# A change to a kernel

A Trainium2 kernel in raw Bass. Each change is traced through the code before it is run; then its result is given, and at the end why.

## The inputs

From the reference program:

~~~python
kernel_name = 'mk_prb_d1_jaxref_r4_10bb3b'
~~~

The reference program's inputs, by name, type and shape:

~~~text
L0_attn_x: float32 [1, 4096, 256]
L0_attn_W_in: float32 [256, 768]
L0_attn_b_in: float32 [768]
L0_attn_k0: float32 [1, 256, 128]
L0_attn_k1: float32 [1, 256, 128]
L0_attn_gamma: float32 [256]
L0_attn_beta: float32 [256]
L0_attn_W_out: float32 [256, 256]
L0_attn_b_out: float32 [256]
L0_ffn_w_gate: int32 [768, 256]
L0_ffn_w_up: int32 [768, 256]
L0_ffn_w_down: int32 [256, 768]
~~~

## The kernel

This version passes the check below. Parts that the changes do not touch are left out, as marked.

~~~python
import math
from contextlib import ExitStack
import concourse.bass as bass
from concourse import mybir
P = 128
ALU = mybir.AluOpType
ACT = mybir.ActivationFunctionType
F32 = mybir.dt.float32
F16 = mybir.dt.float16
BF16 = mybir.dt.bfloat16
I32 = mybir.dt.int32
U32 = mybir.dt.uint32
AX = mybir.AxisListType
def hyena_ffn_kernel(nc, x, W_in, b_in, k0, k1, gamma, beta, W_out, b_out, w_gate, w_up, w_down, out):
    T, D = x.shape[1], x.shape[2]
    K = k0.shape[2]
    H = w_gate.shape[0]
    NB = T // P
    KD = D // P
    HB = H // P
    CG = 16
    CH = CG // 2
    NG = D // CG
    CR = 32
    NR = D // CR
# ... lines 26 to 46 stand in the diff
    def step_of(p, late, early):
        return min(b for b in range(LAST) if blocks_by(b, late, early) > p)
# ... lines 49 to 52 left out
    CHUNK = 512
    TPC = CHUNK // P
# ... lines 55 to 62 stand in the diff
    TINY = 1e-30
    EXPONENT = 0x7F800000
    XN_MAX = 16.0
    TOP = 2.0 ** 15
# ... lines 67 to 72 stand in the diff
    taps_seq = nc.dram_tensor("taps_seq", [2 * PER_V + K], F16, kind="Internal").ap()
    with ExitStack() as ctx:
        def sb(name, shape, dt=F32):
            return ctx.enter_context(nc.sbuf_tensor(name, shape, dt))
# ... lines 77 to 81 left out
        xT = sb("xT", [P, 4, T], F16)
        x1y2 = sb("x1y2", [P, D, NB])
        bands = sb("bands", [P, 2, CG, 2, W], F16)
# ... lines 85 to 92 stand in the diff
        hhl = sb("hhl", [P, 3, 2, CHUNK], F16)
        ybuf = sb("ybuf", [P, 4 * D])
        bias = sb("bias", [P, 3 * D])
        bout = sb("bout", [P, D])
        ident32 = sb("ident32", [P, P])
        stats = sb("stats", [P, 8, 6])
        mv = sb("mv", [P, NB, 2])
        lns = sb("lns", [P, 8, NB])
# ... lines 101 to 103 left out
        ones = sb("ones", [P, P])
        pmw = sb("pmw", [P, P])
        dgm = sb("dgm", [P, P])
# ... lines 107 to 111 left out
        ymax = sb("ymax", [P, NG, NB])
        gb_row = dgm[0:2 * KD, :]
        r1, r2, r1p, nmr, ls0, r2r = (lns[:, i, :] for i in range(6))
# ... lines 115 to 121 stand in the diff
            assert at[name] <= flat.shape[1]
            return flat[:, at[name] - n:at[name]]
        band_flat = [bands[:, v, :, :, :].rearrange("p c e w -> p (c e w)").bitcast(F32) for v in range(2)]
        vx_flat = [vx[:, s, :, :, :].rearrange("p i c b -> p (i c b)") for s in range(2)]
        vhl_flat = [vhl[:, s, :, :, :].rearrange("p e c b -> p (e c b)").bitcast(F32) for s in range(2)]
        hhl_flat = hhl[:, :, :, :].rearrange("p r e t -> p (r e t)").bitcast(F32)
# ... lines 128 to 139 stand in the diff
        ones16 = borrow("hh", hhl_flat, P // 2).bitcast(BF16)
        xr = sb("xr", [P, 4, 4, P], F16)
        conv_lo = xr[:, :, :, :].rearrange("p r i t -> p (r i t)").bitcast(F32)[:, 0:2 * CH * NB].rearrange("p (h c b) -> p h c b", h=2, b=NB)
# ... lines 143 to 148 left out
        x_bank = [bank_g, bank_u, bank_d[1]]
        w_bank = bank_d[0]
# ... lines 151 to 153 left out
        x_loaded = [sem(f"x_loaded{i}") for i in range(NBATCH)]
        win_loaded, gb_loaded, bin_loaded, bout_loaded = sem("win_loaded"), sem("gb_loaded"), sem("bin_loaded"), sem("bout_loaded")
        k_loaded, wout_loaded, int_loaded = sem("k_loaded"), sem("wout_loaded"), [sem(f"int_loaded{i}") for i in range(3)]
# ... lines 157 to 160 left out
        scl_ready, wgs_ready, wqh_ready, wql_ready, bias_ready = (
            sem("scl_ready"), [sem(f"wgs_ready{k}") for k in range(2)], sem("wqh_ready"), [sem(f"wql_ready{k}") for k in range(2)],
            sem("bias_ready"))
        kscale_ready, kpad_ready, kpad_stored = sem("kscale_ready"), sem("kpad_ready"), sem("kpad_stored")
        sdg_mm, sdg_ready = sem("sdg_mm"), sem("sdg_ready")
        half_stats, stats_ready, r_ready, r2_ready, r2r_ready = (
            sem("half_stats"), sem("stats_ready"), sem("r_ready"), sem("r2_ready"), sem("r2r_ready"))
# ... lines 168 to 170 left out
        pm_ready, pm_tp, rm_ready, max_mm = sem("pm_ready"), sem("pm_tp"), sem("rm_ready"), sem("max_mm")
        ffn_consts = sem("ffn_consts")
        flag_ready, sc_ready, unit_tp, unit_h, unit_l = sem("flag_ready"), sem("sc_ready"), sem("unit_tp"), sem("unit_h"), sem("unit_l")
        proj_mm, proj_ev, vx_ready, vh_ready, vl_ready = (
            sem("proj_mm"), sem("proj_ev"), sem("vx_ready"), sem("vh_ready"), sem("vl_ready"))
        res_ready, bout_added = sem("res_ready"), sem("bout_added")
# ... lines 177 to 184 left out
        st_ready, ysc_ready, y_tp, yh_ready, yl_ready, out_mm, out_ready = (
            sem("st_ready"), sem("ysc_ready"), sem("y_tp"), sem("yh_ready"), sem("yl_ready"), sem("out_mm"), sem("out_ready"))
        out_stored = sem("out_stored")
        def c(i, n=1):
            return cst[:, i:i + n]
        C_MAX, C_REC, C_POW, C_SC = 0, 3, 6, 9
        C_GS, C_HS, C_FS, C_T = 12, 13, 14, 15
        C_OP, C_OM, C_OS = 16, 17, 18
        def col(ap, i):
            return ap[:, i:i + 1]
        def pair_src(q):
# ... lines 196 to 209 stand in the diff
            return max(m for m in range(NBATCH) if CUTS[m] <= b)
        def banks_of(G):
            return None if G >= NG - 2 else NPB * (G // 2 + 1) + 2 * (G % 2)
        block = ctx.enter_context(nc.Block())
        @block.sync
        def _(sp):
            def load_x(m):
                s = slice(CUTS[m], CUTS[m + 1])
                sp.dma_start(res[:, s, :], x_v[:, s, :]).then_inc(x_loaded[m], 16)
            load_x(0)
            sp.dma_start(win[:, :, :], W_in.rearrange("(k p) n -> p k n", p=P)).then_inc(win_loaded, 16)
# ... lines 221 to 227 left out
            sp.dma_start(bout[:, :], bass.AP(b_out.tensor, b_out.offset, [[0, P], [1, D]])).then_inc(bout_loaded, 16)
            sp.dma_start(wout[:, :, :], W_out.rearrange("(k p) n -> p k n", p=P)).then_inc(wout_loaded, 16)
            sp.wait_ge(kpad_ready, 2)
            for h in range(KD):
                for v in range(2):
                    dst = bass.AP(taps_seq.tensor, taps_seq.offset + v * PER_V + h * P * 2 * W, [[2 * W, P], [1, 2 * W]])
                    sp.dma_start(dst, kpd[:, h, v, :, :].rearrange("p e w -> p (e w)")).then_inc(kpad_stored, 16)
            tail = bass.AP(taps_seq.tensor, taps_seq.offset + 2 * PER_V, [[K, 1], [1, K]])
            sp.dma_start(tail, kpd[0:1, 0, 0, 0, 0:K]).then_inc(kpad_stored, 16)
            sp.wait_ge(kpad_stored, 16 * 5)
            for G in range(NG):
                for v in range(2):
                    for h in range(2):
                        if G == 0 and v == 0:
# ... lines 242 to 250 stand in the diff
            SB = 4
            for i in range(NB // SB):
                sp.wait_ge(out_ready, SB * i + SB)
                sp.dma_start(out_v[:, SB * i:SB * (i + 1), :], res[:, SB * i:SB * (i + 1), :]).then_inc(out_stored, 16)
            sp.wait_ge(out_stored, 16 * (NB // SB))
        @block.tensor
        def _(pe):
            def mm(o, w, m, start, stop):
                return nc.tensor.matmul(o, w, m, start=start, stop=stop, skip_group_check=True)
            pe.wait_ge(consts_ready, 1)
            pe.wait_ge(gb_loaded, 32)
            nc.tensor.transpose(w_bank[:, 0:2 * KD], gb_row[:, :], ident32[0:2 * KD, 0:2 * KD]).then_inc(gb_tp, 1)
            pe.wait_ge(wsq_ready, 2)
            for i in range(2):
                for k in range(KD):
                    last = mm(bank_c[i][:, 0:half], ones16, wsq[:, k, i * half:(i + 1) * half], k == 0, k == KD - 1)
            last.then_inc(norm_mm, 1)
            def transpose_x(b):
# ... lines 269 to 277 stand in the diff
                last.then_inc(x_tp, 1)
# ... lines 279 to 297 left out
            def project(n, b):
# ... lines 299 to 301 left out
                for e, f in ((0, 0), (1, 0), (0, 1)):
                    for k in range(KD):
                        w = wq[:, f, k, :].rearrange("p (i c) -> p i c", i=3)[:, 0:3:2, r * CR:(r + 1) * CR]
                        last = mm(o, xT[:, 2 * e + k, b * P:(b + 1) * P], w, i == 0, i == 5)
# ... lines 306 to 320 stand in the diff
                        last = nc.tensor.transpose(pair_bank(q)[:, (2 * k + r) * P:(2 * k + r + 1) * P], src[:, r, k * P:(k + 1) * P], ident32[:, :])
                last.then_inc(unit_tp, 1)
            def beta_weights(part):
# ... lines 324 to 329 left out
                if k == 0 and i > 0:
                    pe.wait_ge(bias_ready, i)
# ... lines 332 to 340 left out
            def first_stage(b):
                if b < NB:
                    transpose_x(b)
                if b in BETA:
                    beta_weights(BETA.index(b))
                if b == SDG - 1:
                    scale_columns()
                if b == min(V_AT[0], X_AT[0]):
# ... lines 349 to 361 stand in the diff
                    if p > min(b, NB - 1) - 3:
                        pe.wait_ge(xl_ready, p + 1)
                    last = project(p // PB, p)
                    if p % PB == PB - 1:
# ... lines 366 to 379 stand in the diff
                        pe.wait_ge(free, n)
                    steps = [(e, f, k) for e, f in terms for k in range(KD)]
# ... lines 382 to 388 stand in the diff
                    down_part(n - 2, i - 8, general)
            def down_part(n, i, general):
                h = n % HB
                if i == 0:
                    pe.wait_ge(hh_ready, n + 1)
                    pe.wait_ge(hl_ready, n + 1)
                    if h == 0 and n > 0:
                        pe.wait_ge(folded, 2 * (n // HB))
                terms = [(0, 0), (1, 0)] + ([(0, 1)] if general else [])
                t = i // 2
# ... lines 399 to 405 stand in the diff
            def ffn_step(n, general):
                for i in range(16):
# ... lines 408 to 413 stand in the diff
                for i in range(8):
                    conv_channel(G, v, 2 * i)
                    conv_channel(G, v, 2 * i + 1)
# ... lines 417 to 424 stand in the diff
                            pe.wait_ge(proj_ev, m - 1)
                        last = project(m, PB * (m % NPB) + i % PB)
                        if i % PB == PB - 1:
                            last.then_inc(proj_mm, 1)
                    ffn_part(n, i, general)
            def conv_channel(G, v, i):
                r, g = divmod(G, 2)
                if i % CH == 0:
                    pe.wait_ge(band_loaded[v][i // CH], 16 * (G + 1))
# ... lines 434 to 446 left out
                src = vhl[:, r % 2, :, g * CG + i, :] if v == 0 else y1hl[:, :, i, :]
# ... lines 448 to 456 left out
            def find_wo_max():
                pe.wait_ge(proj_ev, NPB * NR - 1)
                pe.wait_ge(wo_max, 1)
                nc.tensor.transpose(bank_p[0][:, 0:P], pmw[:, :], ident32[:, :]).then_inc(wo_tp, 1)
# ... lines 461 to 487 stand in the diff
                    down_part(STEPS - 2, i, general)
                pe.wait_ge(wo_ready, 1)
                pe.wait_ge(y2_ready, 2 * NG)
# ... lines 491 to 505 left out
            def project_out(b):
# ... lines 507 to 510 left out
                elif b >= 2:
                    pe.wait_ge(folded, 2 * NCHUNK - 3 + b)
                o = o_bank[b % 4][:, 0:D]
                n = 0
                for e, f in ((0, 0), (1, 0), (0, 1)):
                    for k in range(KD):
# ... lines 517 to 524 stand in the diff
                body(False)
# ... lines 526 to 528 left out
        def _(act):
# ... lines 530 to 532 left out
            ):
                act.dma_start(dst, src).then_inc(s, 16)
# ... lines 535 to 560 left out
            def evict_x1(j):
                act.wait_ge(x1_mm, 2 * j + 2)
                for b in (2 * j, 2 * j + 1):
                    act.wait_ge(r2r_ready, batch_of(b) + 1)
# ... lines 565 to 571 left out
            def round_pair(q):
                if q == 0:
                    act.wait_ge(sc_ready, 1)
# ... lines 575 to 580 stand in the diff
                if b == WHI + 1:
# ... lines 582 to 592 left out
                        reverse_x(p)
# ... lines 594 to 604 stand in the diff
                nc.scalar.activation(sgh[:, n % 2, :], bank_g[:, :], ACT.Silu, scale=c(C_GS)).then_inc(sg_ready, 1)
            def round_h(n):
                act.wait_ge(h_ready, n + 1)
                if n >= 3:
                    act.wait_ge(down_mm, n - 2)
                nc.scalar.copy(hhl[:, n % 3, 0, :], sgh[:, n % 2, :]).then_inc(hh_ready, 1)
# ... lines 611 to 616 left out
            def round_y1(G, h):
                chans = slice(h * CH, (h + 1) * CH)
                act.wait_ge(y1_ready, 2 * G + h + 1)
# ... lines 620 to 633 stand in the diff
                else:
# ... lines 635 to 640 stand in the diff
                    round_y1(G, 1)
                else:
# ... lines 643 to 667 stand in the diff
                    act.wait_ge(y_tp, b - 3)
                nc.scalar.activation(ysc[:, b % 4, :], x1y2[:, :, b:b + 1].rearrange("p c o -> p (c o)"), ACT.Copy,
                                     scale=col(st[:, 0, :], b)).then_inc(ysc_ready, 1)
# ... lines 671 to 676 left out
            act.wait_ge(st_ready, 1)
# ... lines 678 to 685 left out
        def _(dve):
            chain = [0]
            def link(ins):
                chain[0] += 1
                ins.then_inc(dve_chain, 1)
                dve.wait_ge(dve_chain, chain[0])
            def power_of_two(dst, src, scale):
                link(nc.vector.tensor_scalar(dst, src, TINY, None, ALU.max))
                link(nc.vector.reciprocal(dst, dst))
                link(nc.vector.tensor_scalar(dst.bitcast(U32), dst.bitcast(U32), EXPONENT, None, ALU.bitwise_and))
                return nc.vector.tensor_scalar(dst, dst, scale, None, ALU.mult)
            def block_stats(first, last):
                for b in range(first, last):
                    if b in CUTS:
                        dve.wait_ge(x_loaded[batch_of(b)], 16)
                    ins = nc.vector.bn_stats(stats[:, b % 8, :], res[:, b, :])
                ins.then_inc(half_stats, 1)
            def aggregate(first, last, batches):
                dve.wait_ge(half_stats, batches)
                for b in range(first, last):
                    ins = nc.vector.bn_aggr(mv[:, b, :], stats[:, b % 8, :])
                    if b + 1 in CUTS:
                        ins.then_inc(stats_ready, 1)
            def normalise(b):
                dve.wait_ge(r_ready, batch_of(b) + 1)
                dve.wait_ge(x_tp, b - 3)
# ... lines 712 to 719 stand in the diff
            def evict_x1(j):
                dve.wait_ge(x1_mm, 2 * j + 2)
                dve.wait_ge(r2r_ready, batch_of(2 * j + 1) + 1)
# ... lines 723 to 726 left out
            def reverse_x(b):
                dve.wait_ge(xl_ready, b + 1)
                dve.wait_ge(x1_mm, b - 3)
                nc.vector.tensor_copy(xr[:, b % 4, :, ::-1], xT[:, :, b * P:(b + 1) * P]).then_inc(xrv_ready, 1)
# ... lines 731 to 737 left out
            def split_pair(q):
                dve.wait_ge(unit_h, q + 1)
                nc.vector.scalar_tensor_tensor(out=pair_dst(q, 1), in0=pair_bank(q)[:, :].rearrange("p (k t) -> p k t", k=2),
                                               scalar=pair_src(q)[1], in1=pair_dst(q, 0), op0=ALU.mult,
                                               op1=ALU.subtract).then_inc(unit_l, 1)
            def column_scales():
# ... lines 744 to 753 left out
                for k in range(KD):
                    nc.vector.scalar_tensor_tensor(out=wgm[:, k, :], in0=win[:, k, :], scalar=gb[:, 0, k:k + 1], in1=scl,
# ... lines 756 to 767 stand in the diff
                dve.wait_ge(wqh_ready, 1)
                nc.vector.tensor_tensor(wq[:, 1, 0, :], wgm[:, 0, :], wq[:, 0, 0, :], ALU.subtract).then_inc(wql_ready[0], 1)
            def input_bias(i):
                dve.wait_ge(beta_mm, i + 1)
                cols = slice(i * half, (i + 1) * half)
                nc.vector.tensor_tensor(bias[:, cols], w_bank[:, 0:half], scl[:, cols], ALU.mult).then_inc(bias_ready, 1)
            def weight_flag():
                dve.wait_ge(max_mm, 1)
                link(nc.vector.tensor_reduce(c(C_MAX, 3), w_bank[:, 0:9].rearrange("p (i t) -> p i t", t=3), AX.X, ALU.max))
                link(nc.vector.tensor_reduce(c(C_T), c(C_MAX, 3), AX.X, ALU.max))
                nc.vector.tensor_scalar(flag[:, :], c(C_T), EXACT, None, ALU.is_gt).then_inc(flag_ready, 1)
            def weight_scales():
                link(power_of_two(c(C_SC, 3), c(C_MAX, 3), TOP))
                link(nc.vector.tensor_scalar(c(C_SC, 3), c(C_SC, 3), 1.0, None, ALU.min))
                nc.vector.reciprocal(c(C_REC, 3), c(C_SC, 3)).then_inc(sc_ready, 1)
            def hidden_scale():
                dve.wait_ge(sc_ready, 1)
                nc.vector.tensor_scalar(c(C_GS), c(C_REC), 1.0 / 127.0, None, ALU.mult)
                link(nc.vector.tensor_tensor(c(C_T), c(C_MAX), c(C_MAX + 1), ALU.mult))
                link(nc.vector.tensor_tensor(c(C_T), c(C_T), c(C_SC + 1), ALU.mult))
                link(nc.vector.tensor_scalar(c(C_T), c(C_T), XN_MAX ** 4 * D / 127.0, None, ALU.mult))
                link(power_of_two(c(C_HS), c(C_T), TOP))
            def fold_scale():
                link(nc.vector.reciprocal(c(C_FS), c(C_HS)))
# ... lines 792 to 797 stand in the diff
            nc.vector.tensor_tensor(gnorm[:, 2, :], gnorm[:, 0, :], gnorm[:, 1, :], ALU.min)
# ... lines 799 to 807 left out
            for b in range(1, LAST):
# ... lines 809 to 833 left out
                if b == SDG:
                    dve.wait_ge(sdg_mm, 1)
                    nc.vector.tensor_copy(sdg[:, :], w_bank[:, 0:6]).then_inc(sdg_ready, 1)
                if b == KMAX:
                    dve.wait_ge(k_loaded, 64)
# ... lines 839 to 860 stand in the diff
                nc.vector.scalar_tensor_tensor(out=sgh[:, n % 2, :], in0=bank_u[:, :], scalar=c(C_HS), in1=sgh[:, n % 2, :],
                                               op0=ALU.mult, op1=ALU.mult).then_inc(h_ready, 1)
            def split_h(n):
                dve.wait_ge(hh_ready, n + 1)
                nc.vector.tensor_tensor(hhl[:, n % 3, 1, :], sgh[:, n % 2, :], hhl[:, n % 3, 0, :], ALU.subtract).then_inc(hl_ready, 1)
            def fold(chunk):
                dve.wait_ge(down_mm, HB * (chunk + 1))
                dve.wait_ge(bout_added, TPC * (chunk + 1))
                for a in range(2):
                    tiles = res[:, TPC * chunk + 2 * a:TPC * chunk + 2 * a + 2, :].rearrange("p b d -> p (b d)")
                    nc.vector.scalar_tensor_tensor(out=tiles, in0=bank_d[a][:, :], scalar=c(C_FS), in1=tiles,
                                                   op0=ALU.mult, op1=ALU.add).then_inc(folded, 1)
# ... lines 873 to 899 left out
            def output_maxima():
                nc.vector.tensor_reduce(pmw[:, 0:1], wout[:, :, :].rearrange("p k n -> p (k n)"), AX.X, ALU.max,
                                        apply_absolute_value=True).then_inc(wo_max, 1)
            def diagonal_of_maxima():
                dve.wait_ge(wo_tp, 1)
                link(nc.vector.tensor_reduce(c(C_T), bank_p[0][:, 0:P], AX.X, ALU.max))
                nc.vector.tensor_scalar(dgm[:, 0:4], ident32[:, 0:4], c(C_T), None, ALU.mult).then_inc(wo_rm, 1)
# ... lines 907 to 915 left out
                nc.vector.tensor_tensor(wo[:, 1, :, :], wout[:, :, :], wo[:, 0, :, :], ALU.subtract).then_inc(wo_ready, 1)
# ... lines 917 to 922 stand in the diff
                    link(token_max(G - 1))
                elif G > 0:
                    token_max(G - 1)
                add_halves(G, 0, 0)
                if G < NG - 2:
                    if n >= 0:
                        hidden(n)
                    add_halves(G, 0, 1)
# ... lines 931 to 938 stand in the diff
                    split_y1(G, 0)
                    split_y1(G, 1)
                else:
# ... lines 942 to 951 stand in the diff
                    split_h(n + 1)
                if G == NG - 8:
# ... lines 954 to 958 left out
                if G == NG - 2:
                    scale_output_weights()
# ... lines 961 to 986 stand in the diff
# ... lines 987 to 1001 left out
        def _(pool):
            chain = [0]
            def link(ins):
                chain[0] += 1
                ins.then_inc(pool_chain, 1)
                pool.wait_ge(pool_chain, chain[0])
# ... lines 1008 to 1027 left out
            def second_scales(m):
                s = slice(CUTS[m], CUTS[m + 1])
                var = mv[:, s, 1]
                half_power = minus_half[:, 0:s.stop - s.start]
                link(nc.gpsimd.tensor_tensor(ls0[:, s], var, r1[:, s], ALU.mult))
                link(nc.gpsimd.tensor_tensor(ls0[:, s], ls0[:, s], r1[:, s], ALU.mult))
                link(nc.gpsimd.tensor_scalar(ls0[:, s], ls0[:, s], EPS, None, ALU.add))
                nc.gpsimd.tensor_tensor(r2[:, s], ls0[:, s], half_power, ALU.pow).then_inc(r2_ready, 1)
# ... lines 1036 to 1038 left out
                nc.gpsimd.tensor_scalar(xn[:, b % 4, :], res[:, b, :], col(r1, b), col(nmr, b), ALU.mult, ALU.add).then_inc(xn_ready["P"], 1)
# ... lines 1040 to 1076 left out
            def residual(b):
                pool.wait_ge(xn_ready[NORM[b]], nth(NORM, b, NORM[b]))
                link(nc.gpsimd.tensor_scalar(res[:, b, :], res[:, b, :], col(r1p, b), col(nmr, b), ALU.mult, ALU.add))
                nc.gpsimd.tensor_tensor(res[:, b, :], res[:, b, :], bout[:, :], ALU.add).then_inc(bout_added, 1)
# ... lines 1081 to 1102 stand in the diff
                    round_taps()
# ... lines 1104 to 1111 left out
            pool.wait_ge(bout_loaded, 16)
# ... lines 1113 to 1120 stand in the diff
                pool.wait_ge(x1_biased, G + 1)
                nc.gpsimd.tensor_tensor(y1f[:, chans, :], y1f[:, chans, :], x1y2[:, G * CG + h * CH:G * CG + (h + 1) * CH, :],
                                        ALU.mult).then_inc(y1_ready, 1)
            def gate_2(G, h):
                r, g = divmod(G, 2)
                pool.wait_ge(c_added, 4 * G + 2 + h + 1)
                nc.gpsimd.tensor_tensor(x1y2[:, G * CG + h * CH:G * CG + (h + 1) * CH, :], y1f[:, h * CH:(h + 1) * CH, :],
                                        vx[:, r % 2, 1, g * CG + h * CH:g * CG + (h + 1) * CH, :], ALU.mult).then_inc(y2_ready, 1)
            for G in range(NG):
# ... lines 1130 to 1135 left out
                if banks_of(G) is not None:
                    add_bias(banks_of(G))
                    add_bias(banks_of(G) + 1)
                    split_v(banks_of(G))
# ... lines 1140 to 1145 stand in the diff
    import numpy as np
# ... lines 1147 to 1158 left out
~~~

## The check

Each version is built for the chip and then run in the instruction-level simulator with its race detector on. The run must end, and the outputs must be finite and agree with the reference within bounds. A version can fail by a data race, a semaphore race, a deadlock, NaN or inf, wrong values, a read of memory that it has not written, or a refusal by the build. The simulator fills memory that was never written with NaN and refuses most reads of bytes that still belong to an earlier tile.

## Change 1, to the kernel above

~~~diff
--- before.py
+++ after.py
@@ -26,21 +26,25 @@
     CUTS = (0, 4, 8, 16, 24, NB)
     V_LATE, V_EARLY = 6, 3
     X_LATE, X_EARLY = 5, 4
-    LAST = 46
-    FLIP = 3
+    LAST = 42
+    FLIPS = (6, 8, 12, 20, 28)
     NORM = "AAAAAAPAAPPPPPVPPPVPAPPPPVPPPVPP"
     REVERSE = "AAAAAVAAVAVAVAVAVVAAAAAAAAAAVVAA"
     X1 = "VAAAVAAVVVVVVVAV"
-    PAIR_AT = (22, 24, 28, 31, 35, 40, 41, 43, 44)
     STATS = {1: 1, 2: 2, 3: 1, 4: 4, 5: 1, 6: 2, 7: 1, 9: 3, 10: 2, 11: 1, 14: 4, 17: 2}
-    WHI, WLO, SDG, KMAX = 3, 3, 5, 6
+    WHI, WLO, PLO, SDG, KMAX = 3, 3, 3, 5, 6
     BETA, BIAS = (8, 9, 10, 12, 14, 16), (11, 16)
-    MAXIMA = (5, 8, 9, 10, 11, 12, 13, 14, 15)
-    FLAG = 20
-    SCALES_1, SCALES_2 = (5, 11, 20), (5, 17, 24)
+    SCALES_1, SCALES_2 = (5, 11, 20), (2, 3, 6, 17, 24)
+    INTS = 8
     TAPS = (7, 10, 11, 12, 15)
     ADD_BIAS, ROUND_V, SPLIT_V = (19, 20, 34, 37), (19, 23, 34, 37), (26, 28, 41)
-    FORK = 24
+    MAXIMA = (20, 22, 42, 43, 44, 45, 46, 47, 47)
+    FLAG_PE, FLAG_V = (48, 49), (49, 50, 51, 52)
+    PAIR_PE = (50, 50, 51, 52, 53, 53, 55, 55, 57)
+    PAIR_A = (50, 51, 52, 52, 53, 54, 55, 56, 57)
+    PAIR_V = (50, 51, 52, 52, 53, 54, 55, 56, 57)
+    RESIDUALS = (0, 1, 2, 3, 3, 3, 2, 2, 2, 2, 2, 2, 2, 2, 2, 0)
+    FORK = 2
     NBATCH = len(CUTS) - 1
     def blocks_by(b, late, early):
         return max(0, min(NB, 3 * (b - late + 1) // 2, b - early + 1))
@@ -55,8 +59,9 @@
     NCHUNK = T // CHUNK
     STEPS = NCHUNK * HB
     SG = STEPS // NG
-    LATE = 2
+    LATE = 8
     PAIRS = 3 * HB // 2
+    FOLD_AT = [HB * chunk + HB + 1 for chunk in range(NCHUNK - 1)]
     W = 2 * K
     PER_V = D * 2 * W
     EPS = 1e-5
@@ -67,6 +72,7 @@
     KTOP = 2.0 ** 8
     EXACT = 2048.0
     Y1_SCALE = 0.5 / (TOP * K * KTOP)
+    assert LATE % SG == 2 and LATE > SG * FORK
     assert K == P and NB == 32 and KD == 2 and HB == 6 and SG == 3 and NR == NCHUNK and XN_MAX ** 2 >= D
     x_v = x.rearrange("o (b p) d -> p (o b) d", p=P)
     out_v = out.rearrange("o (b p) d -> p (o b) d", p=P)
@@ -85,8 +91,8 @@
         vx = sb("vx", [P, 2, 2, CR, NB])
         vhl = sb("vhl", [P, 2, 2, CR, NB], F16)
         wq = sb("wq", [P, 2, KD, 3 * D], F16)
-        wgu = sb("wgu", [P, 2, KD, 2 * H], F16)
-        wd = sb("wd", [P, 2, HB, D], F16)
+        wgu = sb("wgu", [P, HB, 2, KD, 2 * P], F16)
+        wd = sb("wd", [P, HB // 2, 2, 2, D], F16)
         wo = sb("wo", [P, 2, KD, D], F16)
         wout = sb("wout", [P, KD, D])
         sgh = sb("sgh", [P, 2, CHUNK])
@@ -115,7 +121,7 @@
         y1f = ybuf[:, 0:2 * D].rearrange("p (c b) -> p c b", b=NB)
         y1hl = ybuf[:, 2 * D:4 * D].bitcast(F16).rearrange("p (e c b) -> p e c b", e=2, b=NB)
         xn = ybuf[:, :].rearrange("p (r d) -> p r d", d=D)
-        st = lns[:, 3:6, :]
+        st = lns[:, 4:7, :]
         at = {}
         def borrow(name, flat, n):
             at[name] = at.get(name, 0) + n
@@ -128,12 +134,12 @@
         win = borrow("b0", band_flat[0], KD * 3 * D).rearrange("p (k n) -> p k n", k=KD)
         wgm = borrow("b0", band_flat[0], KD * 3 * D).rearrange("p (k n) -> p k n", k=KD)
         tsq = borrow("b0", band_flat[0], 3 * D)
-        gu_f = borrow("b1", band_flat[1], 2 * HB * D).rearrange("p (u d) -> p u d", d=D)
+        gu_f = wgu[:, :, :, :, :].rearrange("p q e k t -> p (q e k t)").bitcast(F32).rearrange("p (u d) -> p u d", d=D)
         kin = borrow("b1", band_flat[1], KD * 2 * K).rearrange("p (h v t) -> p h v t", h=KD, v=2)
         wsq = borrow("x0", vx_flat[0], KD * 3 * D // 2).bitcast(BF16).rearrange("p (k n) -> p k n", k=KD)
         bbc = borrow("ym", ymax[:, :, :].rearrange("p g b -> p (g b)"), KD * P).rearrange("p (k n) -> p k n", k=KD)
         kpd = sgh[:, :, :].rearrange("p a t -> p (a t)").bitcast(F16).rearrange("p (h v e w) -> p h v e w", h=KD, v=2, e=2)
-        wd_f = borrow("x1", vx_flat[1], KD * H).rearrange("p (a h) -> p a h", a=KD)
+        wd_f = wd[:, :, :, :, :].rearrange("p j e u d -> p (j e u d)").bitcast(F32).rearrange("p (j a d) -> p j a d", a=KD, d=D)
         bin_row = borrow("h0", vhl_flat[0], 3 * D)
         scl = borrow("h1", vhl_flat[1], 3 * D)
         flip = borrow("hh", hhl_flat, P)
@@ -196,14 +202,13 @@
             if q < HB:
                 return gu_f[:, 2 * q:2 * q + 2, :], c(C_SC + q // (HB // 2))
             j = q - HB
-            return wd_f[:, :, j * D:(j + 1) * D], c(C_SC + 2)
+            return wd_f[:, j, :, :], c(C_SC + 2)
         def pair_bank(q):
-            return w_bank if PAIR_AT[q] <= NB else x_bank[q % 3]
+            return (*x_bank, w_bank)[q % 4]
         def pair_dst(q, e):
             if q < HB:
-                return wgu[:, e, :, 2 * q * P:2 * (q + 1) * P]
-            j = q - HB
-            return wd[:, e, 2 * j:2 * j + 2, :]
+                return wgu[:, q, e, :, :]
+            return wd[:, q - HB, e, :, :]
         def nth(table, b, who):
             return table[:b + 1].count(who)
         def batch_of(b):
@@ -242,9 +247,7 @@
                             for k in range(KD):
                                 sp.wait_ge(wql_ready[k], 1)
                             sp.wait_ge(bias_ready, 2)
-                        elif G == 0:
-                            sp.wait_ge(unit_tp, HB)
-                        else:
+                        elif G > 0:
                             sp.wait_ge(conv_mm[v], 2 * (G - 1) + h + 1)
                         src = bass.AP(taps_seq.tensor, taps_seq.offset + v * PER_V + (G * CG + h * CH) * 2 * W, [[1, P], [1, CH * 2 * W]])
                         sp.dma_start(bands[:, v, h * CH:(h + 1) * CH, :, :].rearrange("p c e w -> p (c e w)"), src).then_inc(band_loaded[v][h], 16)
@@ -269,9 +272,10 @@
                 pe.wait_ge(xn_ready[NORM[b]], nth(NORM, b, NORM[b]))
                 if b >= 3:
                     pe.wait_ge(xl_ready, b - 2)
-                if b - FLIP in CUTS:
-                    s = slice(b - FLIP, CUTS[batch_of(b - FLIP) + 1])
-                    pe.wait_ge(r2_ready, batch_of(b - FLIP) + 1)
+                if b in FLIPS:
+                    m = FLIPS.index(b)
+                    s = slice(CUTS[m], CUTS[m + 1])
+                    pe.wait_ge(r2_ready, m + 1)
                     mm(x_bank[b % 3][:, D:D + s.stop - s.start], flip, r2[:, s], True, True)
                 for k in range(KD):
                     last = nc.tensor.transpose(x_bank[b % 3][:, k * P:(k + 1) * P], xn[:, b % 4, k * P:(k + 1) * P], ident32[:, :])
@@ -306,15 +310,13 @@
                         i += 1
                 return last
             def transpose_pair(q):
-                if PAIR_AT[q] > NB:
+                if q == 0:
                     pe.wait_ge(xl_ready, NB)
-                    q_of_bank = q - len(x_bank)
-                    if PAIR_AT[q_of_bank] > NB:
-                        pe.wait_ge(unit_l, q_of_bank + 1)
-                elif q > 0:
-                    pe.wait_ge(unit_l, q)
-                else:
+                if q == 3:
                     pe.wait_ge(flag_ready, 1)
+                if q >= 4:
+                    pe.wait_ge(unit_l, q - 3)
+                pe.wait_ge(int_loaded[q // 3], 16 if q < 6 else 32)
                 src, _ = pair_src(q)
                 for k in range(2):
                     for r in range(2):
@@ -349,13 +351,6 @@
                     pe.wait_ge(wqh_ready, 2)
                     for k in range(KD):
                         pe.wait_ge(wql_ready[k], 1)
-                if b == FLAG - 3:
-                    pe.wait_ge(pm_ready, 1)
-                    pe.wait_ge(bias_ready, 2)
-                    nc.tensor.transpose(w_bank[:, 0:P], pmw[:, :], ident32[:, :]).then_inc(pm_tp, 1)
-                if b == FLAG - 1:
-                    pe.wait_ge(rm_ready, 1)
-                    mm(w_bank[:, 0:16], ones[:, :], dgm[:, 0:16], True, True).then_inc(max_mm, 1)
                 for p in range(blocks_by(b - 1, V_LATE, V_EARLY), blocks_by(b, V_LATE, V_EARLY)):
                     if p % PB == 0 and p // PB >= 2:
                         pe.wait_ge(proj_ev, p // PB - 1)
@@ -366,14 +361,27 @@
                         last.then_inc(proj_mm, 1)
                 for p in range(blocks_by(b - 1, X_LATE, X_EARLY), blocks_by(b, X_LATE, X_EARLY)):
                     project_x1(p)
-                if b in PAIR_AT:
-                    transpose_pair(PAIR_AT.index(b))
+                prepare(b)
+            def prepare(slot):
+                if slot == FLAG_PE[0]:
+                    pe.wait_ge(pm_ready, 1)
+                    pe.wait_ge(bias_ready, 2)
+                    nc.tensor.transpose(w_bank[:, 0:P], pmw[:, :], ident32[:, :]).then_inc(pm_tp, 1)
+                if slot == FLAG_PE[1]:
+                    pe.wait_ge(rm_ready, 1)
+                    mm(w_bank[:, 0:16], ones[:, :], dgm[:, 0:16], True, True).then_inc(max_mm, 1)
+                for q in range(PAIRS):
+                    if PAIR_PE[q] == slot:
+                        transpose_pair(q)
             def ffn_part(n, i, general):
                 if n < 0:
                     return
                 h = n % HB
                 tok = slice(n // HB * CHUNK, (n // HB + 1) * CHUNK)
                 terms = [(0, 0), (1, 0)] + ([(0, 1)] if general else [])
+                if n == 0 and i == 0:
+                    pe.wait_ge(unit_h, PAIRS)
+                    pe.wait_ge(unit_l, PAIRS)
                 if i < 8:
                     o, u, free, done = ((bank_g, h, sg_ready, gate_mm), (bank_u, HB + h, h_ready, up_mm))[i // 4]
                     if i % 4 == 0 and n > 0:
@@ -382,7 +390,7 @@
                     per = len(steps) / 4
                     for j in range(int(i % 4 * per), int((i % 4 + 1) * per)):
                         e, f, k = steps[j]
-                        last = mm(o[:, :], wgu[:, f, k, u * P:(u + 1) * P], xT[:, 2 * e + k, tok], j == 0, j == len(steps) - 1)
+                        last = mm(o[:, :], wgu[:, u // 2, f, k, (u % 2) * P:(u % 2 + 1) * P], xT[:, 2 * e + k, tok], j == 0, j == len(steps) - 1)
                     if i % 4 == 3:
                         last.then_inc(done, 1)
                 elif n >= 2:
@@ -399,7 +407,7 @@
                 o = bank_d[t // 2][:, (t % 2) * D:(t % 2 + 1) * D]
                 for j in ((0,) if i % 2 == 0 else range(1, len(terms))):
                     e, f = terms[j]
-                    last = mm(o, hhl[:, n % 3, e, t * P:(t + 1) * P], wd[:, f, h, :], h == 0 and j == 0 and t % 2 == 0,
+                    last = mm(o, hhl[:, n % 3, e, t * P:(t + 1) * P], wd[:, h // 2, f, h % 2, :], h == 0 and j == 0 and t % 2 == 0,
                               h == HB - 1 and j == len(terms) - 1)
                 if i == 7:
                     last.then_inc(down_mm, 1)
@@ -408,6 +416,8 @@
                     ffn_part(n, i, general)
             def convolve_beside(G, v, n, general):
                 for i in range(CG):
+                    if v == 1 and i == CH:
+                        prepare(LAST + 6 * G + 4)
                     conv_channel(G, v, i)
                     ffn_part(n, i, general)
             def convolve_ahead(G, v, n, general):
@@ -417,8 +427,11 @@
                     ffn_part(n, i, general)
                 for i in range(8, 16):
                     ffn_part(n, i, general)
-            def project_beside(banks, n, general):
+            def project_beside(G, n, general):
+                banks = banks_of(G)
                 for i in range(16):
+                    if i == 8:
+                        prepare(LAST + 6 * G + 2)
                     if banks is not None:
                         m = banks + i // PB
                         if i % PB == 0:
@@ -461,27 +474,32 @@
             def spread_wo_max():
                 pe.wait_ge(wo_rm, 1)
                 mm(bank_p[0][:, 0:4], ones[:, :], dgm[:, 0:4], True, True).then_inc(wo_all, 1)
+            def first_half(G, general):
+                n = SG * G - LATE
+                if G == NG - 2:
+                    find_wo_max()
+                prepare(LAST + 6 * G)
+                if G < NG - 2:
+                    convolve_beside(G, 0, n, general)
+                else:
+                    convolve_ahead(G, 0, n, general)
+                if G == NG - 2:
+                    spread_wo_max()
+                prepare(LAST + 6 * G + 1)
+            def second_half(G, general):
+                n = SG * G - LATE
+                project_beside(G, n + 1, general)
+                prepare(LAST + 6 * G + 3)
+                if G < NG - 1:
+                    convolve_beside(G, 1, n + 2, general)
+                else:
+                    convolve_ahead(G, 1, n + 2, general)
+                prepare(LAST + 6 * G + 5)
             def body(general):
-                for b in range(FORK, LAST):
-                    first_stage(b)
-                for G in range(NG):
-                    n = SG * G - LATE
-                    if G == NG - 2:
-                        find_wo_max()
-                    if G < NG - 2:
-                        convolve_beside(G, 0, n, general)
-                    else:
-                        convolve_ahead(G, 0, n, general)
-                    if G == NG - 2:
-                        spread_wo_max()
-                    project_beside(banks_of(G), n + 1, general)
-                    if G == 0:
-                        pe.wait_ge(unit_h, PAIRS)
-                        pe.wait_ge(unit_l, PAIRS)
-                    if G < NG - 1:
-                        convolve_beside(G, 1, n + 2, general)
-                    else:
-                        convolve_ahead(G, 1, n + 2, general)
+                second_half(FORK, general)
+                for G in range(FORK + 1, NG):
+                    first_half(G, general)
+                    second_half(G, general)
                 for n in range(STEPS - LATE, STEPS):
                     ffn_step(n, general)
                 for i in range(8):
@@ -517,8 +535,12 @@
                         last = mm(o, yT[:, b % 4, 2 * e + k, :], wo[:, f, k, :], n == 0, n == 5)
                         n += 1
                 last.then_inc(out_mm, 1)
-            for b in range(FORK):
+            for b in range(LAST):
                 first_stage(b)
+            for G in range(FORK):
+                first_half(G, None)
+                second_half(G, None)
+            first_half(FORK, None)
             pe.wait_ge(flag_ready, 1)
             general = pe.value_load(flag[0:1, 0:1], min_val=0, max_val=1)
             with pe.If(general < 1):
@@ -575,6 +597,10 @@
                 act.wait_ge(unit_tp, q + 1)
                 nc.scalar.activation(pair_dst(q, 0), pair_bank(q)[:, :].rearrange("p (k t) -> p k t", k=2), ACT.Copy,
                                      scale=pair_src(q)[1]).then_inc(unit_h, 1)
+            def prepare(slot):
+                for q in range(PAIRS):
+                    if PAIR_A[q] == slot:
+                        round_pair(q)
             normalise(0)
             normalise(1)
             for b in range(LAST):
@@ -594,11 +620,13 @@
                 for j in range(NB // 2):
                     if X_AT[2 * j + 1] + 1 == b and X1[j] == "A":
                         evict_x1(j)
-                if b in PAIR_AT:
-                    round_pair(PAIR_AT.index(b))
                 if b in ROUND_V:
                     round_v(ROUND_V.index(b))
+                prepare(b)
             def silu(n):
+                if n == 0:
+                    act.wait_ge(ffn_consts, 1)
+                    act.wait_ge(kpad_stored, 16 * 5)
                 act.wait_ge(gate_mm, n + 1)
                 if n >= 2:
                     act.wait_ge(hl_ready, n - 1)
@@ -620,14 +648,13 @@
                 if G > 0:
                     act.wait_ge(conv_mm[1], 2 * (G - 1) + h + 1)
                 nc.scalar.activation(y1hl[:, 0, chans, :], y1f[:, chans, :], ACT.Copy, scale=Y1_SCALE).then_inc(y1h_ready, 1)
-            act.wait_ge(ffn_consts, 1)
-            act.wait_ge(kpad_stored, 16 * 5)
             def ffn(n, ops):
                 for op in ops:
                     if n >= 0:
                         op(n)
             for G in range(NG):
                 n = SG * G - LATE
+                prepare(LAST + 6 * G)
                 if G < NG - 2:
                     ffn(n, [silu])
                     copy_lo(G, 0, 0)
@@ -635,6 +662,7 @@
                     copy_lo(G, 0, 0)
                     ffn(n, [silu])
                 copy_lo(G, 0, 1)
+                prepare(LAST + 6 * G + 1)
                 if G < NG - 2:
                     ffn(n, [round_h])
                     round_y1(G, 0)
@@ -643,25 +671,30 @@
                     round_y1(G, 0)
                     round_y1(G, 1)
                     ffn(n, [round_h])
+                prepare(LAST + 6 * G + 2)
                 ffn(n + 1, [silu, round_h])
                 if banks_of(G) is not None:
                     round_v(banks_of(G))
+                prepare(LAST + 6 * G + 3)
                 if G < NG - 1:
-                    silu(n + 2)
+                    ffn(n + 2, [silu])
                     copy_lo(G, 1, 0)
                 else:
                     copy_lo(G, 1, 0)
                     silu(n + 2)
                 if banks_of(G) is not None:
                     round_v(banks_of(G) + 1)
+                prepare(LAST + 6 * G + 4)
                 if G < NG - 1:
-                    round_h(n + 2)
+                    ffn(n + 2, [round_h])
                     copy_lo(G, 1, 1)
                 else:
                     copy_lo(G, 1, 1)
                     round_h(n + 2)
-            silu(STEPS - 2)
-            round_h(STEPS - 2)
+                prepare(LAST + 6 * G + 5)
+            for n in range(STEPS - LATE, STEPS - 1):
+                silu(n)
+                round_h(n)
             silu(STEPS - 1)
             def scale_y(b):
                 if b >= 4:
@@ -712,8 +745,9 @@
                 nc.vector.tensor_scalar(xn[:, b % 4, :], res[:, b, :], col(r1, b), col(nmr, b), ALU.mult, ALU.add).then_inc(xn_ready["V"], 1)
             def split_x(b):
                 dve.wait_ge(xh_ready, b + 1)
-                if b - FLIP in CUTS:
-                    s = slice(b - FLIP, CUTS[batch_of(b - FLIP) + 1])
+                if b in FLIPS:
+                    m = FLIPS.index(b)
+                    s = slice(CUTS[m], CUTS[m + 1])
                     nc.vector.tensor_copy(r2r[:, s], x_bank[b % 3][:, D:D + s.stop - s.start]).then_inc(r2r_ready, 1)
                 nc.vector.tensor_tensor(xT[:, KD:2 * KD, b * P:(b + 1) * P], x_bank[b % 3][:, 0:D].rearrange("p (k t) -> p k t", k=KD),
                                         xT[:, 0:KD, b * P:(b + 1) * P], ALU.subtract).then_inc(xl_ready, 1)
@@ -756,12 +790,9 @@
                                                    op0=ALU.mult, op1=ALU.mult).then_inc(wgs_ready[k], 1)
             def integer_max(i):
                 if i % 3 == 0:
-                    dve.wait_ge(int_loaded[i // 3], 16)
-                if i < 6:
-                    src = gu_f[:, 2 * i:2 * i + 2, :].rearrange("p u d -> p (u d)")
-                else:
-                    src = wd_f[:, :, (i - 6) * D:(i - 5) * D]
-                ins = nc.vector.tensor_reduce(pmw[:, i:i + 1], src, AX.X if i < 6 else AX.XY, ALU.max, apply_absolute_value=True)
+                    dve.wait_ge(int_loaded[i // 3], 16 if i < 6 else 32)
+                src, _ = pair_src(i)
+                ins = nc.vector.tensor_reduce(pmw[:, i:i + 1], src.rearrange("p r d -> p (r d)"), AX.X, ALU.max, apply_absolute_value=True)
                 if i == 8:
                     ins.then_inc(pm_ready, 1)
             def split_input_weights():
@@ -792,6 +823,24 @@
                 link(nc.vector.tensor_tensor(c(C_FS), c(C_FS), c(C_REC + 1), ALU.mult))
                 link(nc.vector.tensor_tensor(c(C_FS), c(C_FS), c(C_REC + 2), ALU.mult))
                 nc.vector.tensor_scalar(c(C_FS), c(C_FS), 1.0 / 127.0 / 127.0, None, ALU.mult).then_inc(ffn_consts, 1)
+            def prepare(slot):
+                for i in range(9):
+                    if MAXIMA[i] == slot:
+                        integer_max(i)
+                if slot == FLAG_V[0]:
+                    dve.wait_ge(pm_tp, 1)
+                    link(nc.vector.tensor_reduce(c(C_T), w_bank[:, 0:P], AX.X, ALU.max))
+                    nc.vector.tensor_scalar(dgm[:, 0:16], ident32[:, 0:16], c(C_T), None, ALU.mult).then_inc(rm_ready, 1)
+                if slot == FLAG_V[1]:
+                    weight_flag()
+                    weight_scales()
+                if slot == FLAG_V[2]:
+                    hidden_scale()
+                if slot == FLAG_V[3]:
+                    fold_scale()
+                for q in range(PAIRS):
+                    if PAIR_V[q] == slot:
+                        split_pair(q)
             dve.wait_ge(gb_tp, 1)
             link(nc.vector.tensor_copy(gb[:, :, :].rearrange("p i k -> p (i k)"), w_bank[:, 0:2 * KD]))
             link(nc.vector.scalar_tensor_tensor(out=gnorm[:, 0:2, :], in0=gb[:, :, :], scalar=-1.0, in1=gb[:, :, :], op0=ALU.mult, op1=ALU.max))
@@ -839,22 +888,7 @@
                     link(nc.vector.tensor_reduce(kmax[:, 0, :, :], kin[:, :, :, :], AX.X, ALU.max, apply_absolute_value=True))
                     power_of_two(kmax[:, 1, :, :].rearrange("p h v -> p (h v)"), kmax[:, 0, :, :].rearrange("p h v -> p (h v)"),
                                  KTOP).then_inc(kscale_ready, 1)
-                if b in MAXIMA:
-                    integer_max(MAXIMA.index(b))
-                if b == FLAG - 2:
-                    dve.wait_ge(pm_tp, 1)
-                    link(nc.vector.tensor_reduce(c(C_T), w_bank[:, 0:P], AX.X, ALU.max))
-                    nc.vector.tensor_scalar(dgm[:, 0:16], ident32[:, 0:16], c(C_T), None, ALU.mult).then_inc(rm_ready, 1)
-                if b == FLAG:
-                    weight_flag()
-                if b == FLAG + 1:
-                    weight_scales()
-                if b == FLAG + 4:
-                    hidden_scale()
-                if b == FLAG + 6:
-                    fold_scale()
-                if b - 1 in PAIR_AT:
-                    split_pair(PAIR_AT.index(b - 1))
+                prepare(b)
             def hidden(n):
                 dve.wait_ge(sg_ready, n + 1)
                 dve.wait_ge(up_mm, n + 1)
@@ -917,6 +951,7 @@
             earlier = stats[:, :, :].rearrange("p n s -> p (n s)")[:, 0:NB]
             for G in range(NG):
                 n = SG * G - LATE
+                prepare(LAST + 6 * G)
                 if G == NG - 2:
                     diagonal_of_maxima()
                 if G == NG - 1:
@@ -931,8 +966,9 @@
                 else:
                     add_halves(G, 0, 1)
                     hidden(n)
-                if G >= 3 and G % 2 == 1:
-                    fold((G - 3) // 2)
+                prepare(LAST + 6 * G + 1)
+                if n in FOLD_AT:
+                    fold(FOLD_AT.index(n))
                 if G < NG - 2:
                     if n >= 0:
                         split_h(n)
@@ -942,10 +978,12 @@
                     split_y1(G, 0)
                     split_y1(G, 1)
                     split_h(n)
+                prepare(LAST + 6 * G + 2)
                 if banks_of(G) is not None:
                     scale_bank(banks_of(G))
                 if n + 1 >= 0:
                     hidden(n + 1)
+                prepare(LAST + 6 * G + 3)
                 if banks_of(G) is not None:
                     scale_bank(banks_of(G) + 1)
                 if n + 1 >= 0:
@@ -961,26 +999,31 @@
                 if G == NG - 1:
                     split_output_weights()
                     nc.vector.tensor_reduce(earlier, ymax[:, 0:NG - 1, :].rearrange("p g b -> p b g"), AX.X, ALU.max)
+                prepare(LAST + 6 * G + 4)
                 add_halves(G, 1, 0)
                 if G < NG - 1:
-                    hidden(n + 2)
-                    split_h(n + 2)
+                    if n + 2 >= 0:
+                        hidden(n + 2)
+                        split_h(n + 2)
                     add_halves(G, 1, 1)
                 else:
                     add_halves(G, 1, 1)
                     hidden(n + 2)
+                prepare(LAST + 6 * G + 5)
             link(token_max(NG - 1))
-            split_h(STEPS - 3)
-            hidden(STEPS - 2)
-            dve.wait_ge(bout_added, NB)
-            link(nc.vector.tensor_tensor(st[:, 2, :], earlier, ymax[:, NG - 1, :], ALU.max))
-            link(power_of_two(st[:, 0, :], st[:, 2, :], TOP))
-            nc.vector.tensor_scalar(st[:, 1, :], st[:, 0, :], c(C_OS), None, ALU.mult).then_inc(st_ready, 1)
-            split_h(STEPS - 2)
-            hidden(STEPS - 1)
-            dve.wait_ge(st_ready, 1)
-            link(nc.vector.reciprocal(st[:, 1, :], st[:, 1, :]))
-            split_h(STEPS - 1)
+            split_h(STEPS - LATE - 1)
+            for n in range(STEPS - LATE, STEPS):
+                hidden(n)
+                if n == STEPS - LATE:
+                    link(nc.vector.tensor_tensor(st[:, 2, :], earlier, ymax[:, NG - 1, :], ALU.max))
+                    link(power_of_two(st[:, 0, :], st[:, 2, :], TOP))
+                    nc.vector.tensor_scalar(st[:, 1, :], st[:, 0, :], c(C_OS), None, ALU.mult).then_inc(st_ready, 1)
+                if n == STEPS - 1:
+                    dve.wait_ge(st_ready, 1)
+                    link(nc.vector.reciprocal(st[:, 1, :], st[:, 1, :]))
+                if n in FOLD_AT:
+                    fold(FOLD_AT.index(n))
+                split_h(n)
             def split_y(b):
                 dve.wait_ge(yh_ready, b + 1)
                 o = y_bank[b % 4][:, 0:D]
@@ -1081,22 +1124,24 @@
             def split_input_weights():
                 pool.wait_ge(wqh_ready, 2)
                 nc.gpsimd.tensor_tensor(wq[:, 1, 1, :], wgm[:, 1, :], wq[:, 0, 1, :], ALU.subtract).then_inc(wql_ready[1], 1)
-            pool.wait_ge(x_loaded[0], 16)
-            pool.dma_start(gu_f[:, 0:HB, :], w_gate.rearrange("(u p) d -> p u d", p=P)).then_inc(int_loaded[0], 16)
-            pool.dma_start(gu_f[:, HB:2 * HB, :], w_up.rearrange("(u p) d -> p u d", p=P)).then_inc(int_loaded[1], 16)
-            pool.dma_start(wd_f[:, :, :], w_down.rearrange("(a p) h -> p a h", p=P)).then_inc(int_loaded[2], 16)
+            def load_integers():
+                pool.dma_start(gu_f[:, 0:HB, :], w_gate.rearrange("(u p) d -> p u d", p=P)).then_inc(int_loaded[0], 16)
+                pool.dma_start(gu_f[:, HB:2 * HB, :], w_up.rearrange("(u p) d -> p u d", p=P)).then_inc(int_loaded[1], 16)
+                for a in range(KD):
+                    pool.dma_start(wd_f[:, :, a, :], w_down[a * P:(a + 1) * P, :].rearrange("p (j d) -> p j d", d=D)).then_inc(int_loaded[2], 16)
             first_scales(0)
             first_scales(1)
-            second_scales(0)
-            second_scales(1)
-            split_input_weights()
-            for b in range(4, LAST):
+            for b in range(2, LAST):
+                if b == INTS:
+                    load_integers()
                 if b in SCALES_1:
                     first_scales(SCALES_1.index(b) + 2)
                 if b + 2 < NB and NORM[b + 2] == "P":
                     normalise(b + 2)
                 if b in SCALES_2:
-                    second_scales(SCALES_2.index(b) + 2)
+                    second_scales(SCALES_2.index(b))
+                if b == PLO:
+                    split_input_weights()
                 if b in TAPS[:2]:
                     scale_taps(TAPS.index(b))
                 if b == TAPS[2]:
@@ -1113,8 +1158,8 @@
             link(nc.gpsimd.tensor_scalar(r1p, r1, 1.0, None, ALU.add))
             residual(0)
             def residuals_of(G):
-                first, n = (3 * G - 2, 3) if G < 4 else (2 * G + 2, 2)
-                return range(first, first + n) if 0 < G < NG - 1 else ()
+                first = 1 + sum(RESIDUALS[:G])
+                return range(first, first + RESIDUALS[G])
             def gate_1(G, h):
                 chans = slice(h * CH, (h + 1) * CH)
                 pool.wait_ge(c_added, 4 * G + h + 1)
@@ -1140,6 +1185,8 @@
                     split_v(banks_of(G) + 1)
                 gate_2(G, 0)
                 gate_2(G, 1)
+            for b in range(1 + sum(RESIDUALS), NB):
+                residual(b)
 _INS = ["L0_attn_x", "L0_attn_W_in", "L0_attn_b_in", "L0_attn_k0", "L0_attn_k1", "L0_attn_gamma", "L0_attn_beta",
         "L0_attn_W_out", "L0_attn_b_out", "L0_ffn_w_gate", "L0_ffn_w_up", "L0_ffn_w_down"]
 def kernel(**inputs):
~~~

### Trace

1. The hunks in order.
   - Constants: LAST 46 to 42, FLIPS, new slot tables, FORK 2 (now a group index), LATE 2 to 8, FOLD_AT.
   - wgu and wd reshaped. `gu_f` and `wd_f` now alias wgu and wd; before they borrowed band and vx space. `st` moves from lns rows 3:6 to 4:7.
   - `pair_bank` rotates over four banks; `pair_src` and `pair_dst` reindexed.
   - sync: the `unit_tp` wait before the G=0, v=1 bands goes.
   - PE: FLIPS, `prepare(slot)`, operands, body split into halves.
   - ACT, DVE: `prepare`, late FFN steps, tail loops. Pool: integer loads at b=8, SCALES_2, RESIDUALS, residual tail.

2. Sizes. wgu was 2·2·1536 = 6144 f16; now 6·2·2·256 = 6144. wd was 2·6·256 = 3072; now 3·2·2·256 = 3072. `gu_f` is 3072 F32 = 12·256, and `wd_f` is 1536 = 3·2·256. No growth.

3. Does in-place conversion overwrite unread integers? Pair q<6 has F32 source units 2q, 2q+1, f16 elements 1024q..1024q+1023. `wgu[:, q, e, :, :]` spans 1024q + 512e, 512 long, so both halves land on exactly pair q's source. The same holds for wd: `wd_f[:, j, :, :]` is 512 F32, and `wd[:, j, e]` is two runs of 512 f16. The first overwrite is `round_pair(q)`, after `unit_tp >= q+1`, whose increment is on the last transpose of the pair. The maxima reads are earlier: `pm_ready` (i=8), then `pm_tp`, `rm_ready`, `max_mm`, `flag_ready`, `sc_ready`; `round_pair(0)` waits `sc_ready`. Closed.

4. Content of a pair. `gu_f` is filled as "(u p) d -> p u d": unit u holds rows uP..uP+127. The transposes write bank column (2k+r)P, so destination [k][r·128+t] is hidden unit 2q+r, contraction half k. The gate reads `wgu[:, u // 2, f, k, (u % 2) * P:...]`: the same unit. For up, u = 6+h, pair 3+h//2, while gu_f holds up at units 6..11. Pair 3 is units 6,7. Correct. The scale index is q//3: gate 0, up 1. Down: `wd_f[:, j, a, :]` = w_down[aP+p, j·256+d]. Transpose r=a, k half: output partition is hidden j·256+kP+partition, column r·P+p is d. Thus `wd[:, j, e, k, :]` is hidden block 2j+k, and the reader takes `h // 2, f, h % 2`. Correct.

5. Loads: int_loaded[2] receives two DMAs, 32, and both consumers wait 32. For q<6, index q//3 is 0 or 1, at 16. The DMA source for w_down has 768 columns per row viewed as (j d), matching [P,3,256]. Do the old borrows leave early users of wgu or wd? The names borrowed were bands and vx, not these. Whether the hidden lines borrow wgu is not printed.

6. Does moving the wait on `unit_tp` out of sync expose bands[1]? `kin` still borrows b1. Its readers are KMAX (DVE) and the taps scaling, rounding and splitting; the tap stores follow `kpad_ready`, and sync waits `kpad_stored` 80 before any band load. kpad is made from kin, so kin is finished. For b0, the bias and wql waits remain. vx[1] no longer holds wd_f. The Pool loads at b=8 touch only wgu/wd. Closed.

7. `st` moves to rows 4:7; lns has 8 rows. r1, r2, r1p, nmr, ls0, r2r are rows 0..5. Old st (3..5) covered nmr, which demanded `bout_added >= NB` before the write; that wait is removed. New st covers ls0, r2r and row 6. ls0 is last used in second_scales(4), b=24. r2r is read by evict_x1 and perhaps gates x1, finished in the first stage; DVE reaches st after the last maxima, which depend on x1 products. nmr stays intact for late residuals. Closed.

8. second_scales now at b=2,3,6,17,24. SCALES_1 gives batch 2 at b=5, before 6; batch 3 at 11, before 17; batch 4 at 20, before 24. FLIPS 6, 8, 12, 20, 28: the PE waits r2_ready m+1. Does Pool at b=2..6 deadlock with PE? Of the normalises, Pool before second_scales(2) does only normalise(7) at b=5 (NORM[6] is P: "AAAAAAP", so at b=4 normalise(6); NORM[7] is A). normalise(6) needs x_tp of about 3, before PE block 6. Pool b=6 has normalise(8) (A), none. So of the normalises r2_ready 3 needs only that; Pool also passes split_input_weights (`wqh_ready` 2) at b=3 and first_scales(2) at b=5 first. FLIPS[2]=12 is fine. m=3 at PE 20: Pool b=17 is preceded by normalise up to 18, needing x_tp 15; fine. m=4 at 28: Pool b=24 after normalise up to 25, fine. x1 of blocks 0 and 1 is evicted at X_AT[1]+1: X_LATE is 5, so p=0 and 1 are projected by b≈5,6. DVE's evict_x1 waits `r2r_ready`, which DVE itself produces in split_x(6).

9. Is that a DVE self-deadlock? blocks_by(b,5,4) = min(3(b-4)//2, b-3). b=5: min(1,2)=1; b=6: min(3,3)=3; so block 0 at 5, blocks 1,2 at 6; pair 0 is X_AT[1]=6, evicted by V at about b=7 or 8. split_x(6) comes at or before that trip. Block 4 (batch 1): b=8 gives 5, so blocks 4 at 8 and 5 at 9, evicted after split_x(8). Block 8: b=12 gives 9, evicted near 14, after 12. Block 16: b=20 gives 17; after 20. Block 24 at 28. Closed. x_bank column D on is 256..272, inside the bank.

10. Does LAST=42 cover everything? blocks_by(41,6,3)=min(54,39)→32; X_AT gives 32 at b=35. ADD_BIAS 37, SPLIT_V 41 < 42. MAXIMA 20, 22 then 42..47. Groups: slot = 42+6G+s, so 48 is G=1 s=0.

11. Slot order. DVE: maxima 42..47,47 in G=0: seven entries (42,43,44,45,46,47,47), nine total. PE slot 48 (G=1 start): waits pm_ready from DVE slot 47. DVE reaches slot 47 after add_halves(0,1,1), which needs conv G=0 v=1, done. PE slot 49: waits rm_ready, DVE slot 49. DVE slot 49 follows add_halves(1,0,·), needing conv(1,0), which PE issued between 48 and 49. DVE then at 49 does FLAG_V[0] rm_ready and FLAG_V[1]... `FLAG_V = (49, 50, 51, 52)`: weight_flag at 50. PE: max_mm at 49, transposes at 50 for q=0,1. q=3 waits flag_ready at PE 52; pair_bank(3)=w_bank, which holds the maxima product. q=2 is slot 51.

12. x_bank is bank_g, bank_u, bank_d[1], free of FFN until n=0 at G=3 (n=3·3-8=1, so n=0 is G=2's `n+2`: 6-8+2=0). n=0 is in convolve_beside(2,1,0), the second half of G=2. PE pair slots: G=1 is 48..53, G=2 is 54..59. q=8 at 57 = G=2 s=3, before convolve_beside. Inside it, at i=0, ffn_part(0,0) waits unit_h and unit_l ≥ 9. ACT q=8 at 57 then silu(0) after: fine. DVE q=8 at 57 precedes add_halves(2,1,0). ffn_part(0,0) comes after conv_channel i=0.

13. Cross waits for pairs: PE q≥4 waits unit_l ≥ q-3. PE q=4,5 at 53,53: unit_l 2 from DVE slot 51 (q=1). q=4 needs unit_l ≥ 1 (DVE 50), q=5 ≥ 2 (51). q=6 at 55: ≥3 (DVE q=2 at 52). q=7 at 55: ≥4 (DVE q=3 at 52). q=8 at 57: ≥5 (53). DVE q=4 at 53 waits unit_h 5; ACT q=4 at 53; PE q=4 at 53.
   ACT q=3 at 52 needs PE q=3 at slot 52, the middle of conv(1,1). ACT slot 52 precedes copy_lo(1,1,1), needing the second half: PE's prepare at i==CH is before that. ACT q=1 at 51, PE 50: fine. ACT q=2 at 52. DVE 52: before add_halves(1,1,0), fold_scale, then q=2, q=3. PE reaches 52 needing band and conv bank waits for G=1, v=1, i<8, whose bank waits are unprinted; these likely need previous halves.
   PE q=4 at 53 needs DVE slot 50, past. PE q=6 at 55: DVE 52 past. ACT q=6 at 55 needs PE 55. Slot 55 on PE follows conv(2,0); ACT 55 follows copy_lo(2,0,1). Fine. ACT q=5 at 54, PE 53.

14. Flag before fork: pe value_load after first_half(2), FLAG done at G=1. The first halves with general None have n<0 and return before use of general; G=2 first: n=-2, fine. But other engines' slots are not branched.

15. Slot 49/50 for w_bank = bank_d[0]: max_mm product at PE 49 is read by DVE at 50 (weight_flag); q=3 waits flag_ready, whose reduce was linked. Beta weights done by `bias_ready >= 2`. weight_scales at 50 makes C_SC; ACT q=0 at 50 waits sc_ready. DVE q=0 at 50 waits unit_h 1, after weight_scales in the same prepare. `pair_src(q)[1]` on DVE is read after unit_h, which follows sc_ready. C_T: hidden_scale uses it after. x_bank use by q=0: waits xl_ready NB; r2r is read from the same banks before that increment, queue order. x1 products may use other banks; not printed.

16. sgh: kpd aliases sgh; ACT silu(0) waits kpad_stored 80. hidden(0) waits sg_ready. hhl: flip and ones16 borrow hh; FLIPS last at 28, first round_h far later, after PE order.

17. FOLD_AT = [7,13,19,25,31,37,43] for NCHUNK 8; STEPS 48, NG 16. Step n in the DVE loop is SG·G-8: n ≡ 1 mod 3, all ≡ 1 mod 3: 7,13,19,25,31,37 yes, 43 ≡ 1. Values: G=5→7, 7→13, 9→19, 11→25, 13→31, 15→37. 43 is in the tail (40..47). fold(0) at n=7 waits down_mm 6. PE does down n-2 in step n: down(5) in PE step 7, in convolve_beside(5,0). DVE has done hidden(7), before it split_h(6). PE down(5) in i 8..15 needs hl_ready 6: split_h(5) done at G=4, n+2=6. Good. PE then down(6) with h==0 waits folded 2: PE step 8, DVE fold at 5 precedes hidden(8). Good. For G=15, convolve_ahead. n=37: `down_part` 35 in i≥8, DVE hidden(37) then fold(5), then split_h(37): good.

18. fold(chunk) waits bout_added 4(chunk+1). Pool residuals: RESIDUALS sums 0,1,2,3,3,3 = 12 by G=5; with residual(0), available after G=5. fold(0) in G=5 needs 4: through G=3 there are 1+6=7. fold(1), G=7 needs 8: through G=6 1+14=15. Through G=14: 12+2·9=30, plus 1 = 31; tail residual(31). fold(5) at G=15 needs 24. fold(6) in the tail needs 28. fold(7) waits 32, in unprinted lines; the tail residual supplies it.

19. The tail: silu(40..46), round_h each, silu(47). PE runs steps 40..47. DVE: split_h(39) = STEPS-LATE-1, since G=15 has n+2=39 hidden. Then hidden(n), split_h(n). silu(n≥2) waits hl_ready n-1, round_h(n) waits h_ready n+1. ACT silu(47) before its round_h(47), presumably in scale_y lines after st_ready. DVE n=47: hidden(47), then `dve.wait_ge(st_ready, 1)`, reciprocal, split_h(47) waiting hh_ready 48. In-flight reciprocal of st[1] versus ACT reading st row 0 only. st write of st[:,1] from the earlier trip is waited on. PE flow: down(46) waits hl 47; fine.
   ACT after the loop: `act.wait_ge(st_ready, 1)` follows the loop's end, st_ready set at n=40. Closed.

20. PE end-of-loop: folded for h==0, chunk 7: down(42) in step 44 waits folded 14; fold(6) at DVE n=43. Good. FOLD before split_h(43): fold(6) waits down_mm 42, i.e. down(41), in PE step 43, needing hl 42; PE step 43 needs h_ready 43. Good.

21. Weighing. Every printed alias, semaphore count and slot order closes. The riskiest new access is the in-place rewrite of wgu and wd over their own integers, closed by `act.wait_ge(unit_tp, q + 1)` and by `sc_ready` standing behind the maxima. Residual doubt rests on unprinted convolution bank waits and race-detector strictness. The forecast is a pass.

Verdict before the run: it passes the check (chance of passing: 75 in 100).

### Result

The version passed the check.

## Why change 1 passed

A near version deadlocked:

~~~text
DeadlockException: Deadlock detected!
simulate(): machine quiescent with 16 timeline(s) still parked — deadlock:
  core 0 I-11274: parked on SemWait { wait: SyncWait { sync_type: semaphore, id: 182, ant_name: Some("gate_mm"), wait_mode: sem_ge_imm, wait_value: Some(1), wait_reg: None }, receive_overhead_ns: 8 }
  core 0 I-12393: parked on SemWait { wait: SyncWait { sync_type: semaphore, id: 161, ant_name: Some("unit_h"), wait_mode: sem_ge_imm, wait_value: Some(3), wait_reg: None }, receive_overhead_ns: 7 }
[cut]
~~~

From that version to this one:

~~~diff
--- before.py
+++ after.py
@@ -41,9 +41,9 @@
     MAXIMA = (20, 22, 42, 43, 44, 45, 46, 47, 47)
     FLAG_PE, FLAG_V = (48, 49), (49, 50, 51, 52)
-    PAIR_PE = (48, 48, 49, 50, 51, 51, 52, 52, 53)
-    PAIR_A = (51, 51, 52, 52, 53, 53, 54, 54, 55)
-    PAIR_V = (51, 51, 52, 52, 53, 53, 54, 54, 55)
+    PAIR_PE = (50, 50, 51, 52, 53, 53, 55, 55, 57)
+    PAIR_A = (50, 51, 52, 52, 53, 54, 55, 56, 57)
+    PAIR_V = (50, 51, 52, 52, 53, 54, 55, 56, 57)
     RESIDUALS = (0, 1, 2, 3, 3, 3, 2, 2, 2, 2, 2, 2, 2, 2, 2, 0)
-    FORK = 1
+    FORK = 2
     NBATCH = len(CUTS) - 1
     def blocks_by(b, late, early):
@@ -60,5 +60,5 @@
     STEPS = NCHUNK * HB
     SG = STEPS // NG
-    LATE = 5
+    LATE = 8
     PAIRS = 3 * HB // 2
     FOLD_AT = [HB * chunk + HB + 1 for chunk in range(NCHUNK - 1)]
~~~

The easiest place to break is the order of weight preparation against the first FFN step. On PE, `ffn_part(0, 0)` holds the queue at `pe.wait_ge(unit_h, PAIRS)` and `pe.wait_ge(unit_l, PAIRS)`, both 9. So all nine pairs must be issued earlier on PE, ACT and DVE. That rule follows from the code.

With `LATE = 8`, n = 0 is G = 2's `n + 2`, after slot 42 + 12 + 3 = 57. `PAIR_PE`, `PAIR_A` and `PAIR_V` all end at 57, so every queue passes its last pair first.

In the near version `LATE = 5` puts n = 0 at G = 1's `n + 2`, after slot 51. `PAIR_A` there has only pairs 0 and 1 by slot 51; the rest are at 52 to 55. ACT therefore meets `silu(0)` before `round_pair(2)` and parks on `gate_mm` 1. DVE, at slot 52, parks in `split_pair(2)` on `unit_h` 3. PE cannot supply `gate_mm`: it waits for `unit_h` 9, and its own pairs 6 to 8 sit at slots 52 and 53, behind that wait. The message gives the semaphores and values; the engines are likely, read from the code, and PE's wait is not in the part shown.

On a chip. No chip run of this version is shown, and a pass in the simulator leaves that open.

The trace in hindsight. The forecast was right. Step 12 decided it.

- Step 3: "`wd[:, j, e]` is two runs of 512 f16": one run; the two values of e give two.
- Step 8: "does only normalise(7) at b=5": `NORM[7]` is A, so Pool normalises 6 at b=4. "normalise up to 18, needing x_tp 15": trip 17 reaches 19, hence 16. "up to 25": trip 24 reaches 26.
- Step 9: "256..272": the widest slice is 8, so 256..264.
- Step 12: "free of FFN until n=0 at G=3": G=2, as it then says.

Step 7 (eviction of x1), step 8 (Pool's `x_tp` wait), and step 13 ("likely") rested on left-out lines. The pass settles their doubts for the simulator only.

To carry over. When weight preparation is moved into slots beside a pipeline, compute the slot of the first consumer on every in-order queue, and check that each producer's last slot comes before it on PE, ACT and DVE.
